# A change to a kernel

A Trainium2 kernel in raw Bass. Each change is traced through the code before it is run; then its result is given, and at the end why.

## The inputs

From the reference program:

~~~python
kernel_name = 'mk_decoder_postln_d1_seqx_r4_331bc4'
~~~

The reference program's inputs, by name, type and shape:

~~~text
x: float32 [16, 112, 1024]
ctx_4096: float32 [16, 375, 1024]
L0_attn_Wqkv: float32 [1024, 768]
L0_attn_bqkv: float32 [768]
L0_attn_Wo: float32 [256, 1024]
L0_attn_bo: float32 [1024]
L0_xattn_Wq: float32 [1024, 1024]
L0_xattn_bq: float32 [1024]
L0_xattn_Wk: float32 [1024, 1024]
L0_xattn_bk: float32 [1024]
L0_ffn_gate_qweight: int32 [128, 2752]
L0_ffn_gate_scales: float32 [8, 2752]
L0_ffn_gate_qzeros: int32 [8, 344]
L0_ffn_gate_g_idx: int32 [1024]
L0_ffn_up_qweight: int32 [128, 2752]
L0_ffn_up_scales: float32 [8, 2752]
L0_ffn_up_qzeros: int32 [8, 344]
L0_ffn_up_g_idx: int32 [1024]
L0_ffn_down_qweight: int32 [344, 1024]
L0_ffn_down_scales: float32 [21, 1024]
L0_ffn_down_qzeros: int32 [21, 128]
L0_ffn_down_g_idx: int32 [2752]
~~~

## The kernel

This version passes the check below. Parts that the changes do not touch are left out, as marked.

~~~python
from contextlib import ExitStack
import numpy as np
import concourse.bass as bass
from concourse import mybir
F32 = mybir.dt.float32
F16 = mybir.dt.float16
BF16 = mybir.dt.bfloat16
I32 = mybir.dt.int32
U32 = mybir.dt.uint32
ALU = mybir.AluOpType
ACT = mybir.ActivationFunctionType
AX = mybir.AxisListType
RMAX = bass.bass_isa.ReduceOp.max
P = 128
EPS = 1e-5
PASSES = ((0, 0), (0, 1), (1, 0))
def decoder_layer(nc, t_in, out):
    x_d, ctx_d = t_in["x"], t_in["ctx_4096"]
    NB, S, D = x_d.shape
# ... lines 20 to 24 left out
    KC = D // P
    HC = HD // P
    GB = 4
    NG = NB // GB
    TG = GB * S
    NT = NB * S
    NI = -(-FF // P)
    FP = NI * P
    LASTC = FF - (NI - 1) * P
    TT = NT // P
    HALF = 512
    CP = [min(P, CTX - c * P) for c in range(-(-CTX // P))]
# ... lines 37 to 39 left out
    NP = 4
    NF = NT // 2
    OPS = 7
# ... lines 43 to 49 left out
    h_d = nc.dram_tensor("h_scratch", (TT, P, NI, 2, P), F16).ap()
# ... lines 51 to 54 left out
    with ExitStack() as ctx:
# ... lines 56 to 59 left out
        ARENA = 203 * 1024
        arena = sb("arena", [P, ARENA // 4], F32)
        def carve(byte, shape, dt):
            size = {F32: 4, I32: 4, U32: 4, F16: 2, BF16: 2}[dt]
            n = int(np.prod(shape)) * size
            assert byte % 4 == 0 and n % 4 == 0 and byte + n <= ARENA, (byte, n)
            v = arena[:, byte // 4:(byte + n) // 4]
            if dt is not F32:
                v = v.bitcast(dt)
            if len(shape) == 2:
                v = v.rearrange("p (a b) -> p a b", b=shape[1])
            elif len(shape) == 3:
                v = v.rearrange("p (a b c) -> p a b c", b=shape[1], c=shape[2])
            elif len(shape) == 4:
                v = v.rearrange("p (a b c d) -> p a b c d", b=shape[1], c=shape[2], d=shape[3])
            return v
        at_x2t = 0
        at_tab = at_x2t + KC * NT * 4
        at_rest = at_tab + 4 * 2 * D + 2 * FP + 2 * 2 * D
# ... lines 79 to 88 left out
        x2t = carve(at_x2t, [2, KC, NT], F16)
        wk = carve(at_x2t, [KC, D], F32)
        wq = [carve(at_x2t + KC * D * 4 + i * KC * P * 4, [KC, P], F32) for i in range(2)]
# ... lines 92 to 133 left out
        flat = [t_in[f"L0_ffn_{m}_scales"].shape[0] * t_in[f"L0_ffn_{m}_scales"].shape[1] // P
# ... lines 135 to 151 left out
        sel_w = carve(at_xb + 2 * sum(NX) + 2, [FP], BF16)
        assert at_xb + 2 * sum(NX) + 2 + 2 * FP <= at_tab
        SUMS = KC * NT * 4
# ... lines 155 to 161 stand in the diff
        qw = [[carve(at_f + (s * 2 + m) * 4 * P, [P], U32) for m in range(2)] for s in range(2)]
        at_f += 16 * P
        wbuf_d = carve(at_f, [D], F32)
# ... lines 165 to 171 stand in the diff
        h_f = carve(at_f, [TG], F32)
        g_a = [carve(at_f + (1 + i) * TG * 4, [TG], F32) for i in range(2)]
        g_b, g_c, g_d = [carve(at_f + (3 + i) * TG * 4, [TG], F32) for i in range(3)]
        g_act = g_a[0]
        up_c = wf32[:, D:D + TG]
# ... lines 177 to 193 stand in the diff
        yf = [carve(at_x2t + (2 + i) * D * 4, [D], F32) for i in range(2)]
        ident = sb("ident", [P, P], F32)
        ones = sb("ones", [P, 1], F32)
# ... lines 197 to 205 left out
        bqc, bkc, v2, v2s, c0 = col("bqc", KC), col("bkc", KC), col("v2", KC), col("v2s", KC), col("c0")
# ... lines 207 to 223 left out
        psum = ctx.enter_context(nc.psum_tensor("psum", [P, 8 * 512], F32))
        bk = [psum[:, i * 512:(i + 1) * 512] for i in range(8)]
# ... lines 226 to 242 left out
        s_x1o = [sem(f"x1_parts_out{i}") for i in range(2)]; s_x1t = [sem(f"x1T_pair{q}_in") for q in range(NB // 2)]
# ... lines 244 to 260 left out
        s_wk = sem("wk_in"); s_wq = [sem(f"wq_in{i}") for i in range(2)]
# ... lines 262 to 277 left out
        s_z = sem("no_low_part"); s_wh = sem("weights_hi_ready"); s_wl = sem("weights_lo_ready")
# ... lines 279 to 285 left out
        s_pr, PR0 = s_qk, 2 * HC * NG
# ... lines 287 to 293 left out
        s_tt, TT0 = s_xs[0:2], 16 * NG
# ... lines 295 to 301 left out
        NGATHER = 3 * NI - 1
        def down_no(i):
            if isinstance(i, int) and i >= NI - 2:
                return NGATHER - NI + i
            return 3 * i + 4
        def is_last(i):
            return isinstance(i, int) and i == NI - 1
        def chunk_in(n, c):
            return (32 if c == CC - 1 else 16) * (n + 1)
        def known(n, limit):
            return isinstance(n, int) and n < limit
# ... lines 313 to 326 left out
        def _(dve):
# ... lines 328 to 335 left out
            def norm_stats(y, k, summed, first):
                n = y.shape[0]
                for h in range(2):
                    dve.wait_ge(summed, first + h)
                    dve.bn_stats(st[0:n, 6 * h:6 * h + 6], y[:, h * HALF:(h + 1) * HALF]).then_inc(s_st, 1)
# ... lines 341 to 345 left out
            def x1_lo(n, b):
                dve.wait_ge(s_x1h, n + 1)
                dve.scalar_tensor_tensor(x1p[0:S, b % 2, 1, :], yo[0:S, b % 2, :], XS, x1p[0:S, b % 2, 0, :],
                                         ALU.mult, ALU.subtract).then_inc(s_x1l, 1)
            def norm_apply(y, k, done):
                n = y.shape[0]
                dve.wait_ge(s_rstd, k + 1)
                dve.tensor_scalar(y, y, mv[0:n, 0:1], rstd[0:n, :], ALU.subtract, ALU.mult).then_inc(done, 1)
            def x_lo(g, places):
                for k in places:
                    c = KC - 1 - k
                    dve.wait_ge(s_xh, KC * g + k + 1)
                    dve.scalar_tensor_tensor(xtp[:, 1, c, :], bk[xt_bank[k % 4]][:, 0:TG], fx, xtp[:, 0, c, :],
                                             ALU.mult, ALU.subtract).then_inc(s_xl, 1)
# ... lines 360 to 388 left out
            def self_attention(g, more, beside=()):
# ... lines 390 to 419 left out
                for c in range(HC):
                    dve.wait_ge(s_oh, HC * g + c + 1)
                    dve.scalar_tensor_tensor(otp[:, 1, c, :], bk[3 - c][:, 0:TG], fo, otp[:, 0, c, :], ALU.mult,
                                             ALU.subtract).then_inc(s_ol, 1)
# ... lines 424 to 429 left out
                for b in range(GB):
# ... lines 431 to 435 left out
                    for h in range(2):
                        cols = slice(h * HALF, (h + 1) * HALF)
                        dve.wait_ge(s_w, 2 * n + h + 1)
                        dve.scalar_tensor_tensor(yo[0:S, b % 2, cols], bk[4 + 2 * (b % 2) + h][0:S, :], ko[0:S, :],
                                                 xr[0:S, b % 2, cols], ALU.mult, ALU.add).then_inc(s_y, 1)
# ... lines 441 to 567 left out
            for k in range(KC):
                c = KC - 1 - k
                dve.wait_ge(s_wph, k + 1)
                dve.scalar_tensor_tensor(wqp[:, c, 1, :], wqkv[:, c, :], fww[:, 0:1], wqp[:, c, 0, :], ALU.mult,
                                         ALU.subtract).then_inc(s_wpl, 1)
# ... lines 573 to 606 left out
            def context_largest(n):
                dve.wait_ge(s_cr, n + 1)
                dve.tensor_reduce(pwc, rows_of_max[0 if known(n, 2) else 1], AX.X, ALU.max).then_inc(s_cf, 1)
# ... lines 610 to 622 left out
            def context_lo(n, b, c):
                dve.wait_ge(s_ch, CC * n + c + 1)
                dve.scalar_tensor_tensor(cxp[b % 2][0:CP[c], c, 1, :], cx[0:CP[c], c, :], fc[0:CP[c], b:b + 1],
                                         cxp[b % 2][0:CP[c], c, 0, :], ALU.mult, ALU.subtract).then_inc(s_cl, 1)
# ... lines 627 to 632 left out
            def add_attended(n, b):
# ... lines 634 to 640 left out
                dve.wait_ge(s_yout[b % 2], 16 * NB // 2 + slot_fills(n, b))
                if not known(n, 2):
                    dve.wait_ge(s_lo, n - 1)
                for h in range(2):
                    cols = slice(h * HALF, (h + 1) * HALF)
                    dve.wait_ge(s_at, 2 * n + h + 1)
                    dve.scalar_tensor_tensor(y[:, cols], bk[6 + h][0:S, :], rc3[0:S, b:b + 1],
                                             xr3[0:S, b % 2, cols], ALU.mult, ALU.add).then_inc(s_y3, 1)
# ... lines 649 to 680 left out
            def largest_of_m(lo, hi, to):
                dve.wait_ge(s_me, 2 + hi)
# ... lines 683 to 716 left out
            for c in reversed(range(KC)):
                dve.wait_ge(s_mh, KC - c)
                dve.scalar_tensor_tensor(mp[:, c, 1, :], m32[:, c, :], fm, mp[:, c, 0, :], ALU.mult,
                                         ALU.subtract).then_inc(s_ml, 1)
# ... lines 721 to 731 left out
            def masked(q, kind, s, e):
                if kind < 2:
                    w = wf32[:, kind * D:(kind + 1) * D]
                    dve.wait_ge(s_qw[s], 32 * (e + 1))
                    if not isinstance(q, int) or q >= 2:
                        dve.wait_ge(s_wh, q - 1)
                        dve.wait_ge(s_wl, q - 1)
# ... lines 739 to 742 left out
                else:
                    w = wbuf_d
                    dve.wait_ge(s_qd, 16 * (NI + 1) if is_last(e) else 16 * (e + 1))
                    dve.tensor_scalar(w.bitcast(U32), w.bitcast(U32), nib.bitcast(U32), 15,
                                      ALU.logical_shift_right, ALU.bitwise_and).then_inc(s_dq, 1)
            def scaled(q, kind, done=None):
# ... lines 749 to 756 left out
                dve.tensor_tensor(w, w.bitcast(U32), zeros, ALU.subtract).then_inc(s_dq, 1)
                dve.wait_ge(s_dq, 2 * q + 2)
                dve.tensor_tensor(w, w, scales, ALU.mult).then_inc(s_wf if done is None else done, 1)
            def dequant(q, kind, s, e):
                masked(q, kind, s, e)
                scaled(q, kind)
            def weight_sums(q, j):
# ... lines 764 to 771 left out
                dve.tensor_tensor(s2, s1, g1, ALU.subtract).then_inc(s_cmb, 1)
                dve.wait_ge(s_cmb, count + 3)
                dve.tensor_tensor(s4, g2, s2, ALU.subtract).then_inc(s_wf, 1)
            def hidden_f32(i, p, up, gate):
                n = LASTC if is_last(i) else P
# ... lines 777 to 781 left out
            def hidden_lo(i, p):
                n = LASTC if is_last(i) else P
                t, u, first = half_of(p, i)
                if first:
                    dve.wait_ge(s_ho[u], 32 * (i + 1))
                dve.wait_ge(s_hh, 4 * i + p + 2)
                cols = slice(t * TG, (t + 1) * TG)
                dve.tensor_tensor(h_st[0:n, 1, cols], h_f[0:n, :], h_st[0:n, 0, cols], ALU.subtract).then_inc(s_hl, 1)
            def hidden(i, t):
                if is_last(i):
# ... lines 792 to 794 left out
                hidden_f32(i, t, up_c if is_last(i) else bk[2 + t % 2][:, 0:TG], g_act)
                hidden_lo(i, t)
            def sum_lo(p, i):
                dve.wait_ge(s_th, TH0 + 2 * p + 2 - i)
                dve.scalar_tensor_tensor(xabp[i][0:S, 1, :].rearrange("p (c q) -> p c q", c=KC),
                                         xab[i][0:S, :].rearrange("p (q c) -> p c q", c=KC), XF,
                                         xabp[i][0:S, 0, :].rearrange("p (c q) -> p c q", c=KC),
# ... lines 802 to 827 stand in the diff
                dve.wait_ge(s_ad, AD0 + 7 * v + k)
            def six(v, b, bank):
# ... lines 830 to 849 left out
            def mixed_chunk(i, s, e):
                q = 3 * i + 2
                last = known(i, NI)
                v = 2 * (i - NP)
# ... lines 854 to 873 left out
                dequant(down_no(i), 2, s, i)
# ... lines 875 to 883 left out
            dequant(0, 0, 0, 0)
            dequant(1, 1, 0, 0)
# ... lines 886 to 891 stand in the diff
            mixed_chunk(NI - 2, 0, NI // 2 - 1)
            chunk(NI - 1, 1, NI // 2 - 1, False)
            with dve.Fori(0, TT // 2) as e:
                for s in range(2):
# ... lines 896 to 898 left out
                    for c in range(2):
                        cols = slice(c * HALF, (c + 1) * HALF)
                        dve.wait_ge(s_d, 2 * tile + c + 1)
                        dve.scalar_tensor_tensor(yf[s][:, cols], bk[2 * s + c], inv_d, xf[s][:, cols],
# ... lines 903 to 906 left out
        def _(pool):
# ... lines 908 to 947 left out
            pool.wait_ge(s_wk, 48)
            pool.memset(acc_v, 0.0).then_inc(s_pv, 1)
            pool.tensor_tensor(pc, bqc, bkc, ALU.mult).then_inc(s_pv, 1)
# ... lines 951 to 954 left out
            def m_chunk(e, i):
                m = 2 * e + i
                pool.wait_ge(s_wq[i], 16 * (e + 1))
                pool.tensor_tensor(part.rearrange("p (c x) -> p c x", c=KC), wq[i],
                                   bkc.unsqueeze(2).to_broadcast([P, KC, P]), ALU.mult).then_inc(s_uc, 1)
                for k, w in enumerate((D // 2, D // 4, D // 8)):
                    pool.wait_ge(s_uc, 4 * m + k + 1)
                    to = part[:, 0:w] if w > P else acc_u[:, bass.ds(m * P, P)]
                    pool.tensor_tensor(to, part[:, 0:w], part[:, w:2 * w], ALU.add).then_inc(s_uc, 1)
                pool.wait_ge(s_uc, 4 * m + 4)
                pool.tensor_tensor(part, wk[:, bass.ds(m, 1), :].rearrange("p o d -> p (o d)"),
                                   bqc[:, bass.ds(m, 1)].to_broadcast([P, D]), ALU.mult).then_inc(s_pu, 1)
# ... lines 967 to 973 left out
            def g_lo(k, y, q):
                t = slice(q * 2 * S, (q + 1) * 2 * S)
                pool.wait_ge(s_ge, k + 1)
                pool.tensor_tensor(gtp[:, 1, y, t], g_f, gtp[:, 0, y, t], ALU.subtract).then_inc(s_gl, 1)
            def x2_lo(n):
                pool.wait_ge(s_hi, n + 1)
                pool.tensor_tensor(x2p[0:S, 1, :], x2f[0:S, :], x2p[0:S, 0, :], ALU.subtract).then_inc(s_lo, 1)
            def cross_attention(g, more):
                for b, n, has in batches(g, more):
                    if not known(n, 1):
                        inverse_std(NB + n - 1, S)
# ... lines 985 to 987 left out
                    if not known(n, 1):
# ... lines 989 to 999 left out
            def low_part_of_last(q):
                pool.wait_ge(s_wl, q)
                pool.memset(wds[1][LASTC:P, 1, :], 0.0).then_inc(s_z, 1)
                pool.wait_ge(s_z, 1)
                pool.wait_ge(s_wh, q + 1)
# ... lines 1005 to 1012 stand in the diff
                    ins = pool.tensor_tensor(wds[s][:, 1, :], wbuf_d, wds[s][:, 0, :], ALU.subtract)
                elif sums:
                    low_of_operands(s, 4, OPS)
# ... lines 1016 to 1018 left out
                ins.then_inc(s_wl, 1)
            for m in range(2):
                low_part(m, 0, m)
            inverse_std(2 * NB - 1, S)
            x2_lo(NB - 1)
            def row_sums(p):
                (one1, one2), (two1, two2) = [
                    [x[0:S, :].rearrange("p (q c) -> p q c", c=KC)[:, :, h * KC // 2:(h + 1) * KC // 2] for h in range(2)]
                    for x in xab]
                pool.wait_ge(s_tx, TX0 + 32 * (p + 1))
                pool.tensor_tensor(two2, two2, two1, ALU.subtract).then_inc(s_tb, 1)
                pool.tensor_tensor(two1, two1, one1, ALU.subtract).then_inc(s_tb, 1)
                pool.wait_ge(s_tb, TB0 + 4 * p + 2)
                pool.tensor_tensor(one1, two2, one1, ALU.add).then_inc(s_tb, 1)
                pool.wait_ge(s_tb, TB0 + 4 * p + 3)
# ... lines 1034 to 1041 stand in the diff
                    low_part_of_last(down_no(i))
                else:
                    low_part(down_no(i), s, 2)
            def mixed_chunk(i, s):
                low_part(3 * i + 2, 1 - s, 0)
                if not known(i, NI):
                    low_part(3 * i + 3, 1 - s, 1, True)
                low_part(down_no(i), s, 2)
            for i in range(NP):
                chunk(i, i % 2, True)
            with pool.Fori(NP // 2, NI // 2 - 1) as e:
# ... lines 1053 to 1059 left out
        def _(act):
            act.sem_inc(s_me, 2)
            def x_hi(g, places):
                for k in places:
                    act.wait_ge(s_xt, KC * g + k + 1)
                    act.activation(xtp[:, 0, KC - 1 - k, :], bk[xt_bank[k % 4]][:, 0:TG], ACT.Identity, scale=fx).then_inc(s_xh, 1)
            def x1_hi(n, b, filled):
                act.wait_ge(s_n, n + 1)
                act.wait_ge(s_x1o[b % 2], 16 * filled)
                act.activation(x1p[0:S, b % 2, 0, :], yo[0:S, b % 2, :], ACT.Identity, scale=XS).then_inc(s_x1h, 1)
            def self_attention(g, more):
# ... lines 1071 to 1077 left out
                if known(g, 1):
                    act.wait_ge(s_wf1, T["fwo"])
                    for c in range(HC):
                        act.activation(wop[:, c, 0, :], wo[:, c, :], ACT.Identity, scale=fww[:, 1:2]).then_inc(s_woh, 1)
# ... lines 1082 to 1088 left out
                for c in range(HC):
                    act.wait_ge(s_o, HC * g + c + 1)
                    act.activation(otp[:, 0, c, :], bk[3 - c][:, 0:TG], ACT.Identity, scale=fo).then_inc(s_oh, 1)
# ... lines 1092 to 1098 left out
            for k in range(KC):
# ... lines 1100 to 1102 left out
                act.activation(wqp[:, c, 0, :], wqkv[:, c, :], ACT.Identity, scale=fww[:, 0:1]).then_inc(s_wph, 1)
# ... lines 1104 to 1108 left out
            wq_v = t_in["L0_xattn_Wq"].rearrange("(p c) x -> p c x", c=KC)
            def m_chunk(e, i, more):
                act.wait_ge(s_m, 2 * e + i + 1)
                if more:
                    act.wait_ge(s_uc, 4 * (2 * e + i) + 1)
                    act.dma_start(wq[i], wq_v[:, :, bass.ds((2 * e + 2 + i) * P, P)]).then_inc(s_wq[i], 16)
                act.activation(m32[:, bass.ds(2 * e + i, 1), :].rearrange("p a b -> p (a b)"),
                               psum[:, i * 1024:(i + 1) * 1024], ACT.Identity).then_inc(s_me, 1)
# ... lines 1117 to 1129 left out
            def x2_hi(n, b):
                act.wait_ge(s_n, NB + n + 1)
# ... lines 1132 to 1139 left out
                act.activation(x2p[0:S, 0, :], x2f[0:S, :], ACT.Identity).then_inc(s_hi, 1)
# ... lines 1141 to 1174 left out
            act.activation(v2, bk[6][:, 0:KC], ACT.Identity)
            act.activation(c0[0:S, :], bk[6][0:S, KC:KC + 1], ACT.Identity).then_inc(s_v2e, 1)
            act.wait_ge(s_fs, T["fm"])
            act.wait_ge(s_me, KC + 2)
            for c in reversed(range(KC)):
                if c < KC - 2:
                    act.wait_ge(s_ml, KC - 2 - c)
                act.activation(mp[:, c, 0, :], m32[:, c, :], ACT.Identity, scale=fm).then_inc(s_mh, 1)
# ... lines 1183 to 1191 left out
            g_out(KC, 0, 1)
            cross_attention(0, True)
            with act.Fori(1, NG - 1) as g:
# ... lines 1195 to 1202 stand in the diff
                    if stored is not None:
                        act.wait_ge(s_wds[s], WS0 + 16 * stored)
                    act.activation(wds[s][:, 0, :], wbuf_d, ACT.Identity).then_inc(s_wh, 1)
                else:
                    high_of_operands(s, 2 * kind, 2 * kind + 2).then_inc(s_wh, 1)
            def silu(p, gate, n=P):
                act.activation(gate[0:n, :], gate[0:n, :], ACT.Silu, scale=inv_g[0:n, :]).then_inc(s_si, 1)
            def hidden_hi(i, p):
                n = LASTC if is_last(i) else P
                t, u, first = half_of(p, i)
                if first:
                    act.wait_ge(s_ho[u], 32 * (i + 1))
                act.wait_ge(s_hf, 4 * i + p + 3)
                act.activation(h_st[0:n, 0, t * TG:(t + 1) * TG], h_f[0:n, :], ACT.Identity).then_inc(s_hh, 1)
            def hidden(i, t):
                joint = is_last(i)
                n = LASTC if joint else P
                act.wait_ge(s_gp, 4 * (i if i < NP else NP) + t + 1)
                act.wait_ge(s_hf, 4 * i + t + 2)
                act.activation(g_act[0:n, :], bk[t % 2][0:n, 0:TG], ACT.Silu, scale=inv_g[0:n, :]).then_inc(s_si, 1)
                if joint:
                    act.activation(up_c[0:n, :], bk[t % 2][P - n:P, 0:TG], ACT.Identity).then_inc(s_uo, 1)
                hidden_hi(i, t)
            def sum_hi(p, i):
                act.wait_ge(s_tb, TB0 + 4 * p + 4 - 2 * i)
                if p:
                    act.wait_ge(s_tt[i], TT0 + 16 * p)
                act.activation(xabp[i][0:S, 0, :].rearrange("p (c q) -> p c q", c=KC),
                               xab[i][0:S, :].rearrange("p (q c) -> p c q", c=KC), ACT.Identity,
                               scale=XF).then_inc(s_th, 1)
            def high_sums(q, s):
                act.wait_ge(s_wf, q + 1)
                high_of_operands(s, 4, OPS)
                high_of_operands(s, 2, 4).then_inc(s_wh, 1)
            def chunk(i, s, more):
                q = 3 * i + 2
# ... lines 1239 to 1261 stand in the diff
                act.activation(g_a[b], bank[0], ACT.Identity).then_inc(s_cp, 1)
            def mixed_chunk(i, s, e):
                q = 3 * i + 2
                last = known(i, NI)
                v = 2 * (i - NP)
                first_copied(i, v, 0, mixed_banks(s, 0))
                high_part(q, 1 - s, 0)
# ... lines 1269 to 1278 left out
                high_part(down_no(i), s, 2, e)
# ... lines 1280 to 1285 left out
            for m in range(2):
                high_part(m, 0, m)
# ... lines 1288 to 1296 left out
        def _(pe):
            def transposed_rows(g, places):
                for k in places:
# ... lines 1300 to 1304 left out
                    for b in range(GB):
                        mm = pe.transpose(bk[xt_bank[k % 4]][:, b * S:(b + 1) * S], xs[0:S, b, KC - 1 - k::KC],
                                          ident[0:S, 0:S])
                    mm.then_inc(s_xt, 1)
            def product(out, pairs, last=None):
                for k, (a, r) in enumerate(pairs):
                    mm = pe.matmul(out, a, r, start=(k == 0), stop=(k == len(pairs) - 1))
                return mm
            pe.wait_ge(s_const, 4)
            def self_attention(g, more):
                pe.wait_ge(s_xl, KC * (g + 1))
                if known(g, 1):
                    for c in reversed(range(KC)):
                        pe.wait_ge(s_wpl, KC - c)
                        for f in range(2):
                            for w, a in PASSES:
                                mm = pe.matmul(bk[2 + f][:, 0:TG], wqp[:, c, w, f * P:(f + 1) * P], xtp[:, a, c, :],
                                               start=(c == KC - 1 and (w, a) == PASSES[0]),
                                               stop=(c == 0 and (w, a) == PASSES[-1]))
                            if c == 0:
                                mm.then_inc(s_qk, 1)
# ... lines 1326 to 1338 left out
                for b in range(GB):
                    t = slice(b * S, (b + 1) * S)
                    mm = product(bk[2][0:S, t], [(qkt[:, c, t], qkt[:, HC + c, t]) for c in range(HC)])
                mm.then_inc(s_s, 1)
                for b in range(1, GB):
                    mm = v_rows(b)
                    if b % 2:
                        mm.then_inc(s_v, 1)
                pe.wait_ge(s_p, g + 1)
                pe.wait_ge(s_ve, 2 * g + 1)
                for b in range(GB):
                    mm = pe.transpose(bk[4][0:S, b * S:(b + 1) * S], pr[0:S, b, :], ident[0:S, 0:S])
                mm.then_inc(s_pt, 1)
# ... lines 1352 to 1355 left out
                for c in range(HC):
                    for b in range(GB):
                        mm = product(bk[3 - c][:, b * S:(b + 1) * S],
                                     [(v_sb[0:S, b, c * P:(c + 1) * P], pt[0:S, b, :])])
                    mm.then_inc(s_o, 1)
# ... lines 1361 to 1386 left out
            pe.wait_ge(s_wk, 48)
            def m_chunk(e, i):
                pe.wait_ge(s_wq[i], 16 * (e + 1))
                pe.wait_ge(s_me, 2 * e + i + 1)
                for h in range(2):
                    mm = product(bk[2 * i + h], [(wq[i][:, c, :], wk[:, c, h * HALF:(h + 1) * HALF])
                                                 for c in range(KC)])
                mm.then_inc(s_m, 1)
# ... lines 1395 to 1412 left out
            for h in range(2):
                mm = pe.matmul(psum[0:S, 2048 + h * HALF:2048 + (h + 1) * HALF], ones[:].to_broadcast([P, S]),
                               acc_u[:, h * HALF:(h + 1) * HALF], start=True, stop=True)
            mm.then_inc(s_ub, 1)
# ... lines 1417 to 1429 left out
            def probs_t(n):
# ... lines 1431 to 1433 left out
                for r in range(CC):
                    mm = pe.transpose(bk[4][0:CP[r], r * P:r * P + S], sp_[0:S, r * P:r * P + CP[r]],
                                      ident[0:S, 0:S])
                mm.then_inc(s_pt3, 1)
# ... lines 1438 to 1463 left out
            for c in reversed(range(KC)):
                pe.wait_ge(s_ml, KC - c)
                for y in range(2):
                    for w, a in PASSES:
                        mm = pe.matmul(bk[2 + y][:, 0:2 * S], mp[:, c, w, y * P:(y + 1) * P], x1t[:, a, c, 0:2 * S],
                                       start=(c == KC - 1 and (w, a) == PASSES[0]),
                                       stop=(c == 0 and (w, a) == PASSES[-1]))
                    if c == 0:
                        mm.then_inc(s_g, 1)
# ... lines 1473 to 1480 left out
            def gather_strips(q, pieces):
                free_banks(q)
                for j in range(8):
                    r, k = j % 4, j // 4
                    rows_ = slice(32 * r, 32 * r + 32)
                    out = psum[:, 2048 + 512 * r + 256 * k:2048 + 512 * r + 256 * k + 256]
                    for m, table, lo, hi in pieces:
                        to, of = out, table[rows_, m, :]
                        if hi - lo < P:
                            to = out.rearrange("p (h c) -> p h c", h=2)[:, :, lo:hi]
                            of = of.rearrange("p (h c) -> p h c", h=2)[:, :, 0:hi - lo]
                        mm = pe.matmul(to, sel[m][rows_, k, :], of, start=True, stop=True)
                mm.then_inc(s_ga, 1)
# ... lines 1494 to 1499 left out
            def gather_down(q, i):
                pe.wait_ge(s_sc, 16 * (i + 1))
                free_banks(q)
                for h in range(2):
                    for k, base in enumerate((2048, 3072)):
                        rows_ = slice(64 * k, 64 * k + 64)
                        mm = pe.matmul(psum[:, base + h * HALF:base + (h + 1) * HALF], selc[rows_, :],
                                       tab_d[rows_, h * HALF:(h + 1) * HALF], start=True, stop=True)
                mm.then_inc(s_ga, 1)
            def chunk(i, s, e, more):
                pe.wait_ge(s_wl, max(3 * i, 1))
                joint = is_last(i)
                for t in range(4):
                    cols = slice(t * TG, (t + 1) * TG)
                    if t == 3:
                        pe.wait_ge(s_x2t, 16 * NB)
                    pe.wait_ge(s_hf, 4 * i + t + 1)
                    for m, done in ((0, s_gp), (1, s_up))[:1 if joint else 2]:
# ... lines 1518 to 1530 stand in the diff
                cols = slice(b * TG, (b + 1) * TG)
                if name in ("X11", "X21", "X22"):
                    k, t = "12".index(name[1]), "12".index(name[2])
                    return x2t[:, a, k * KC // 2 + c, t * NF + b * TG:t * NF + (b + 1) * TG]
                i, k = dict(T2=(0, 0), T4=(0, 1), T1=(1, 0), T3=(1, 1))[name]
# ... lines 1536 to 1542 stand in the diff
                for b in range(2):
                    v = 2 * (i - NP) + b
# ... lines 1545 to 1550 stand in the diff
                        if last:
                            gather_last(3 * i + 2, 1 - s, e + s)
                        else:
                            gather_gu(3 * i + 2, 0, 1 - s, e + s)
                        pe.wait_ge(s_wl, 3 * i + 1)
                    pe.wait_ge(s_ad, AD0 + 7 * v - 2)
                    seventh(bank[1], s, "S2", "T2", b)
                    if b == 1:
                        gather_down(down_no(i), i)
# ... lines 1560 to 1571 left out
            pe.wait_ge(s_y3, 2 * NB)
# ... lines 1573 to 1575 left out
            gather_gu(1, 1, 0, 0)
            pe.wait_ge(s_x2t, 16 * (NB - GB))
            for i in range(NP):
# ... lines 1579 to 1591 stand in the diff
                    pe.wait_ge(s_ht[1], 16)
                elif not known(tile, 2):
                    pe.wait_ge(s_ht[s], 16 * (e + s))
                for c in range(2):
                    if known(tile, 2):
                        pe.wait_ge(s_hf, 4 * NI + 2 if s or c else 4 * NI + 1)
                    else:
                        pe.wait_ge(s_y5, 2 * (tile - 2) + c + 1)
                    cols = slice(c * HALF, (c + 1) * HALF)
                    for i in range(NI):
# ... lines 1602 to 1610 stand in the diff
            for s in range(2):
                down_tile(s, s, 0)
            with pe.Fori(1, TT // 2) as e:
# ... lines 1614 to 1616 left out
        def _(sp):
            wqkv_v = t_in["L0_attn_Wqkv"].rearrange("(p c) f -> p c f", c=KC)
# ... lines 1619 to 1623 left out
            with nc.allow_non_contiguous_dma(reason="short bias columns"):
                sp.dma_start(bqk, t_in["L0_attn_bqkv"][0:2 * HD].rearrange("(c p) -> p c", p=P)).then_inc(s_bias, 16)
            sp.dma_start(vb_b, t_in["L0_attn_bqkv"][2 * HD:3 * HD].partition_broadcast(P)).then_inc(s_bias, 16)
            for m, name in enumerate(("gate", "up", "down")):
                sp.dma_start(s_all[:, at_fl[m]:at_fl[m + 1]], t_in[f"L0_ffn_{name}_scales"].rearrange(
                    "g n -> (g n)").rearrange("(p c) -> p c", p=P)).then_inc(s_tin[0], 16)
                zeros = t_in[f"L0_ffn_{name}_qzeros"].rearrange("g n -> (g n)").bitcast(U32)
                index = t_in[f"L0_ffn_{name}_g_idx"]
# ... lines 1632 to 1635 left out
                    sp.dma_start(qz[1], zeros.rearrange("(p c) -> p c", p=P)).then_inc(s_tin[0], 16)
                    sp.dma_start(x_int[1][0:64, :], index.rearrange("(p c) -> p c", p=64)).then_inc(s_tin[0], 16)
            sp.dma_start(wo, t_in["L0_attn_Wo"].rearrange("(c p) n -> p c n", p=P)).then_inc(s_wo, 16)
# ... lines 1639 to 1650 stand in the diff
                    sp.dma_start(xs[0:S, b, :], rows(x_rows, g * GB + b)).then_inc(s_xs[b], 16)
            def store_parts(n, s):
                sp.wait_ge(s_x1l, n + 1)
# ... lines 1654 to 1658 left out
            def self_attention(g, rows_next, more):
                if rows_next:
                    load_group(g + 2)
                for b in range(GB):
                    if more or b + 2 < GB:
                        sp.wait_ge(s_y, 2 * (g * GB + b + 1))
                        sp.dma_start(xr[0:S, b % 2, :], rows(x_rows, g * GB + b + 2)).then_inc(s_xr[b % 2], 16)
                    sp.wait_ge(s_n, g * GB + b + 1)
                    sp.dma_start(rows(x1_d, g * GB + b), yo[0:S, b % 2, :]).then_inc(s_yout[b % 2], 16)
# ... lines 1668 to 1673 stand in the diff
            sp.wait_ge(s_t, T["idx"])
            for m in range(2):
                sp.dma_start(idx_d[m * D:(m + 1) * D].rearrange("(p c) -> p c", p=P),
# ... lines 1677 to 1698 left out
            for i in range(2):
                sp.wait_ge(s_yout[i], 16 * (NB // 2 + 1))
# ... lines 1701 to 1723 left out
            for i in range(2):
                sp.wait_ge(s_x1o[i], 16 * (NB // 2 + 1))
# ... lines 1726 to 1741 left out
            def store_x2(n, s):
                sp.wait_ge(s_n, NB + n + 1)
# ... lines 1744 to 1748 left out
            def cross_attention(g, more):
                for b, n, has in batches(g, more):
# ... lines 1751 to 1765 left out
                    if not has(1):
                        sp.wait_ge(s_l, NB)
# ... lines 1768 to 1776 left out
            def load_chunk(i, s, w):
                for m, name in enumerate(("gate", "up")):
                    to = qw[s][m][:, 0:w] if w == P else qw[s][0][:, m * w:(m + 1) * w]
                    sp.dma_start(to, t_in[f"L0_ffn_{name}_qweight"][:, bass.ds(i * P, w)].bitcast(
                        U32)).then_inc(s_qw[s], 16)
                for r in range(4):
                    for lo, hi in ((0, 3 * GU), (3 * GU, 4 * GU)):
                        at = 0 if lo == 0 else P
                        sp.dma_start(tabc[s][32 * r + lo:32 * r + hi, :, at:at + w],
                                     tabr_d[:, lo:hi, bass.ds(i * P, w)].rearrange("m g c -> g m c")).then_inc(s_tc[s], 16)
# ... lines 1787 to 1790 left out
            def load_down(i, w):
                rows8 = t_in["L0_ffn_down_qweight"][bass.ds(i * (P // 8), w // 8), :]
                for at in range(0, P, w):
                    sp.dma_start(wbuf_d.bitcast(I32)[at:at + w, :], rows8.unsqueeze(1).to_broadcast([w // 8, 8, D])
                                 ).then_inc(s_qd, 16)
                sp.dma_start(selc, seld_d[bass.ds(i, 1)].rearrange("o q c -> q (o c)")).then_inc(s_sc, 16)
            def load_first_tile():
                sp.wait_ge(s_ho[0], 32 * NI)
                sp.dma_start(ht[0][:, 0:NI - 1], h_d[0, :, 0:NI - 1]).then_inc(s_h0, 16)
            def store_wd(i, s):
                sp.dma_start(wd_d[bass.ds(i, 1)].rearrange("o p x -> p (o x)"),
# ... lines 1802 to 1809 stand in the diff
                    sp.wait_ge(s_tl, TL0 + 2 * p)
                for i in range(2):
                    sp.dma_start(xab[i][0:S, :], rows(x2_d, p + i * NB // 2)).then_inc(s_tx, 16)
            def load_sums(p, i):
                sp.wait_ge(s_tl, TL0 + 2 * p + 2 - i)
                sp.dma_start_transpose(xsum[i].rearrange("p l k t -> p (l k) t")[:, :, p * S:(p + 1) * S],
                                       xabp[i][0:S, :, :].rearrange("p l d -> p (l d)")).then_inc(s_tt[i], 16)
            def store_h(i, u):
                half = slice(u * TT // 2, (u + 1) * TT // 2)
                for l in range(2):
                    of = h_st[:, l, u * NT // 2:(u + 1) * NT // 2].rearrange("p (t c) -> p t c", c=P)
                    to = h_d[half, :, bass.ds(i, 1), l, :].rearrange("t p o c -> p t (o c)")
                    if is_last(i):
                        of, to = of[0:LASTC], h_d[half, l * LASTC:(l + 1) * LASTC, NI - 1, 0, :].rearrange("t p c -> p t c")
                    sp.dma_start(to, of).then_inc(s_ho[u], 16)
            def chunk(i, s, w_down, w_next):
                parts = NGATHER - 1 if is_last(i) else 3 * i + 2
                sp.wait_ge(s_wf, parts)
                sp.wait_ge(s_wh, parts)
                sp.wait_ge(s_wl, parts)
                if 1 <= i < NI - 1:
                    store_wd(i - 1, 1 - s)
                load_down(i, w_down)
                if w_next:
# ... lines 1834 to 1859 stand in the diff
                sp.wait_ge(s_wh, parts)
                sp.wait_ge(s_wl, parts)
# ... lines 1862 to 1871 left out
            store_x2(NB - 1, (NB - 1) % 2)
            load_x2t(NB - 1)
            for i in range(2):
                sp.wait_ge(s_yout[i], 16 * (NB + 1))
            sp.wait_ge(s_selo, 16)
# ... lines 1877 to 1882 stand in the diff
            mixed_chunk(NI - 4, 0, P)
            mixed_chunk(NI - 3, 1, LASTC)
# ... lines 1885 to 1895 stand in the diff
                most = (2 * NI - 1) * P
                sp.dma_start(ht[s].rearrange("p i l c -> p (i l c)")[:, 0:most],
# ... lines 1898 to 1919 left out
_INS = ["x", "ctx_4096", "L0_attn_Wqkv", "L0_attn_bqkv", "L0_attn_Wo", "L0_attn_bo",
        "L0_xattn_Wq", "L0_xattn_bq", "L0_xattn_Wk", "L0_xattn_bk"] + [
    f"L0_ffn_{m}_{p}" for m in ("gate", "up", "down") for p in ("qweight", "scales", "qzeros", "g_idx")]
def kernel(**inputs):
# ... lines 1924 to 1928 left out
    arrays, t_in = {}, {}
    for name in _INS:
        a = _np.ascontiguousarray(inputs[name])
        arrays[f"in_{name}"] = a
        t_in[name] = nc.dram_tensor(f"in_{name}", a.shape, _mybir.dt.from_np(a.dtype), kind="ExternalInput").ap()
# ... lines 1934 to 1937 left out
~~~

## The check

Each version is built for the chip and then run in the instruction-level simulator with its race detector on. The run must end, and the outputs must be finite and agree with the reference within bounds. A version can fail by a data race, a semaphore race, a deadlock, NaN or inf, wrong values, a read of memory that it has not written, or a refusal by the build. The simulator fills memory that was never written with NaN and refuses most reads of bytes that still belong to an earlier tile.

## Change 1, to the kernel above

~~~diff
--- before.py
+++ after.py
@@ -155,7 +155,7 @@
         xsum = [carve(at_rest + i * SUMS // 2, [2, KC, NF], F16) for i in range(2)]
         at_f = at_rest + SUMS
         wgu = [None, None]
-        wgu[0] = carve(at_f, [2, 4 * OPS, P], F16)
+        wgu[0] = carve(at_f, [4 * OPS, 2, P], F16)
         at_f += OPS * 8 * P * 2
         wf32 = carve(at_f, [OPS * HALF], F32)
         at_f += OPS * HALF * 4
@@ -165,7 +165,8 @@
         at_f += 4 * D
         h_st = carve(at_f, [2, NT], F16)
         at_f += NT * 4
-        wgu[1] = carve(at_f, [2, 4 * OPS, P], F16)
+        wgu[1] = carve(at_f, [4 * OPS, 2, P], F16)
+        at_spare = at_f + 8 * D
         at_f += OPS * 8 * P * 2
         wds = [carve(at_f + i * 4 * D, [2, D], F16) for i in range(2)]
         at_f += 8 * D
@@ -177,17 +178,18 @@
         assert at_f + 6 * TG * 4 <= ARENA
         at_pair = at_tab + 28 * P + 2 * D
         xab = [carve(at_pair + i * 4 * D, [D], F32) for i in range(2)]
-        xabp = [carve(ARENA - 4 * D, [2, D], F16), carve(at_pair + 8 * D, [2, D], F16)]
+        xabp = [carve(at_spare, [2, D], F16), carve(at_pair + 8 * D, [2, D], F16)]
         assert at_pair + 12 * D <= at_rest
         NWT = 14
-        wdt = carve(at_rest, [NWT, 2, D], F16)
+        wdt = [carve(at_rest + (1 - k) * SUMS // 2, [NWT // 2, 2, D], F16) for k in range(2)]
         wdb = carve(at_x2t + 16 * D, [NI - 2 - NWT, 2, D], F16)
         assert NWT * 4 * D <= SUMS and 16 * D + (NI - 2 - NWT) * 4 * D <= at_tab
-        WD_GROUPS = ((0, 5), (5, 10), (10, NWT), (NWT, NWT + 3), (NWT + 3, NI - 2))
-        def wd_in(i):
-            if i >= NI - 2:
-                return wds[i % 2]
-            return wdt[:, i] if i < NWT else wdb[:, i - NWT]
+        WD_GROUPS = ((0, 4), (4, 7), (7, 11), (11, NWT), (NWT, NWT + 3), (NWT + 3, NI - 2))
+        def wd_in(lo, hi):
+            if lo >= NWT:
+                return wdb[:, lo - NWT:hi - NWT]
+            k, first = lo // (NWT // 2), lo // (NWT // 2) * (NWT // 2)
+            return wdt[k][:, lo - first:hi - first]
         ht = [carve(at, [NI, 2, P], F16) for at in (at_pair, at_rest + SUMS)]
         assert NI * 4 * P <= at_rest - at_pair and NI * 4 * P <= OPS * 8 * P * 2
         xf = [carve(at_x2t + i * D * 4, [D], F32) for i in range(2)]
@@ -802,26 +804,26 @@
                                          ALU.mult, ALU.subtract).then_inc(s_tl, 1)
             def chunk(i, s, e, more):
                 q = 3 * i + 2
+                if 1 <= i < NP:
+                    for k in (1, 0):
+                        sum_lo(2 * i - 1, k)
                 hidden(i, 0)
                 if more:
                     dequant(q, 0, 1 - s, e + s)
-                    sum_lo(2 * i, 1)
                 hidden(i, 1)
                 if more:
                     masked(q + 1, 1, 1 - s, e + s)
                     scaled(q + 1, 1, s_cmb if mixed(i + 1) else None)
                     if mixed(i + 1):
                         weight_sums(q + 1, i + 1)
-                    sum_lo(2 * i, 0)
-                if is_last(i):
-                    dequant(down_no(i), 2, s, i)
+                    for k in (1, 0):
+                        sum_lo(2 * i, k)
                 hidden(i, 2)
                 if not is_last(i):
                     dequant(down_no(i), 2, s, i)
-                    sum_lo(2 * i + 1, 1)
                 hidden(i, 3)
-                if not is_last(i):
-                    sum_lo(2 * i + 1, 0)
+                if is_last(i):
+                    dequant(down_no(i), 2, s, i)
             def product_in(v, k):
                 dve.wait_ge(s_pr, PR0 + 7 * v + k)
             def summed(v, k):
@@ -886,6 +888,8 @@
             normalise(NB - 1, (NB - 1) % 2)
             for i in range(NP):
                 chunk(i, i % 2, i // 2, True)
+            for k in (1, 0):
+                sum_lo(2 * NP - 1, k)
             with dve.Fori(NP // 2, NI // 2 - 1) as e:
                 for s in range(2):
                     mixed_chunk(2 * e + s, s, e)
@@ -1005,8 +1009,9 @@
                 pool.tensor_tensor(wds[1][0:LASTC, 1, :], wbuf_d[0:LASTC, :], wds[1][0:LASTC, 0, :],
                                    ALU.subtract).then_inc(s_wl, 1)
             def low_of_operands(s, lo, hi):
-                dst = wgu[s][:, :, lo * 4:hi * 4, :].rearrange("p l c n -> p l (c n)")
-                return pool.tensor_tensor(dst[:, 1, :], wf32[:, lo * HALF:hi * HALF], dst[:, 0, :], ALU.subtract)
+                dst = wgu[s][:, lo * 4:hi * 4, :, :]
+                return pool.tensor_tensor(dst[:, :, 1, :], wf32[:, lo * HALF:hi * HALF].rearrange("p (c n) -> p c n", n=P),
+                                          dst[:, :, 0, :], ALU.subtract)
             def low_part(q, s, kind, sums=False):
                 pool.wait_ge(s_wh, q + 1)
                 if kind == 2:
@@ -1034,8 +1039,8 @@
                 pool.tensor_tensor(one2, one2, one1, ALU.subtract).then_inc(s_tb, 1)
             def chunk(i, s, more):
                 if more:
+                    row_sums(2 * i)
                     low_part(3 * i + 2, 1 - s, 0)
-                    row_sums(2 * i)
                     low_part(3 * i + 3, 1 - s, 1, mixed(i + 1))
                     row_sums(2 * i + 1)
                 if is_last(i):
@@ -1195,8 +1200,8 @@
                 cross_attention(g, True)
             cross_attention(NG - 1, False)
             def high_of_operands(s, lo, hi):
-                return act.activation(wgu[s][:, 0, lo * 4:hi * 4, :].rearrange("p c n -> p (c n)"),
-                                      wf32[:, lo * HALF:hi * HALF], ACT.Identity)
+                return act.activation(wgu[s][:, lo * 4:hi * 4, 0, :],
+                                      wf32[:, lo * HALF:hi * HALF].rearrange("p (c n) -> p c n", n=P), ACT.Identity)
             def high_part(q, s, kind, stored=None):
                 act.wait_ge(s_wf, q + 1)
                 if kind == 2:
@@ -1239,23 +1244,23 @@
                 hidden(i, 0)
                 if more:
                     high_part(q, 1 - s, 0)
-                    sum_hi(2 * i, 1)
                 hidden(i, 1)
                 if more:
+                    for k in (1, 0):
+                        sum_hi(2 * i, k)
                     if mixed(i + 1):
                         high_sums(q + 1, 1 - s)
                     else:
                         high_part(q + 1, 1 - s, 1)
-                    sum_hi(2 * i, 0)
-                if is_last(i):
-                    high_part(down_no(i), s, 2, i // 2)
                 hidden(i, 2)
                 if not is_last(i):
                     high_part(down_no(i), s, 2, i // 2 if i > 1 else None)
-                    sum_hi(2 * i + 1, 1)
                 hidden(i, 3)
-                if not is_last(i):
-                    sum_hi(2 * i + 1, 0)
+                if is_last(i):
+                    high_part(down_no(i), s, 2, i // 2)
+                else:
+                    for k in (1, 0):
+                        sum_hi(2 * i + 1, k)
             def first_copied(i, v, b, bank):
                 act.wait_ge(s_pr, PR0 + 7 * v + 1)
                 act.wait_ge(s_hf, 4 * i + 2 * b)
@@ -1518,13 +1523,13 @@
                         if t == 0 and m == 1:
                             pe.wait_ge(s_wl, max(3 * i, 1) + 1)
                         product(bk[2 * m + t % 2][:, 0:TG],
-                                [(wgu[s][:, w, m * KC + c, :], x2t[:, a, c, cols])
+                                [(wgu[s][:, m * KC + c, w, :], x2t[:, a, c, cols])
                                  for c in range(KC) for w, a in PASSES]).then_inc(done, 1)
                     if t == 0 and more:
                         gather_gu(3 * i + 2, 0, 1 - s, e + s)
                     if t == 1 and more:
                         gather_gu(3 * i + 3, 1, 1 - s, e + s)
-                    if t == (1 if joint else 2):
+                    if t == (3 if joint else 2):
                         gather_down(down_no(i), i)
             WEIGHTS = dict(G1=0, G2=1, S3=2, U2=3, S1=4, S2=5, S4=6)
             def rows_operand(name, a, c, b):
@@ -1536,7 +1541,7 @@
                 return xsum[i][:, a, k * KC // 2 + c, cols]
             def seventh(out, s, weights, rows_, b):
                 at = 4 * WEIGHTS[weights]
-                product(out, [(wgu[s][:, w, at + c, :], rows_operand(rows_, a, c, b))
+                product(out, [(wgu[s][:, at + c, w, :], rows_operand(rows_, a, c, b))
                               for c in range(KC // 2) for w, a in PASSES]).then_inc(s_pr, 1)
             def mixed_chunk(i, s, e):
                 last = known(i, NI)
@@ -1545,6 +1550,9 @@
                     bank = mixed_banks(s, b)
                     if b == 0:
                         pe.wait_ge(s_wl, 3 * i)
+                    else:
+                        for k in range(2):
+                            pe.wait_ge(s_tt[k], TT0 + 8 * NB)
                     pe.wait_ge(s_ad, AD0 + 7 * v - 5)
                     seventh(bank[0], s, "G1", "X11", b)
                     if b == 0:
@@ -1579,13 +1587,12 @@
                 chunk(i, i % 2, i // 2, True)
             pe.wait_ge(s_hf, 4 * NP + 2)
             for i in range(2):
-                pe.wait_ge(s_tt[i], TT0 + 8 * NB)
+                pe.wait_ge(s_tt[i], TT0 + 4 * NB)
             with pe.Fori(NP // 2, NI // 2 - 1) as e:
                 for s in range(2):
                     mixed_chunk(2 * e + s, s, e)
             mixed_chunk(NI - 2, 0, NI // 2 - 1)
             chunk(NI - 1, 1, NI // 2 - 1, False)
-            pe.wait_ge(s_wl, NGATHER)
             pe.wait_ge(s_h0, 32)
             def down_tile(tile, s, e):
                 if known(tile, 2) and s == 1:
@@ -1602,9 +1609,12 @@
                         for k, (lo, hi) in enumerate(WD_GROUPS):
                             if known(tile, 1) and c == 0 and i == lo:
                                 pe.wait_ge(s_wdl[k], WL0 + 16)
+                        if known(tile, 1) and c == 0 and i == NI - 1:
+                            pe.wait_ge(s_wl, NGATHER)
+                        weights = wds[i % 2] if i >= NI - 2 else wd_in(i, i + 1)[:, 0]
                         passes = PASSES if i < NI - 1 else ((0, 0), (1, 0))
                         for w, a in passes:
-                            mm = pe.matmul(bk[2 * s + c], ht[s][:, i, a, :], wd_in(i)[:, w, cols],
+                            mm = pe.matmul(bk[2 * s + c], ht[s][:, i, a, :], weights[:, w, cols],
                                            start=(i == 0 and (w, a) == PASSES[0]),
                                            stop=(i == NI - 1 and (w, a) == passes[-1]))
                     mm.then_inc(s_d, 1)
@@ -1639,12 +1649,6 @@
             sp.dma_start(bo_b, t_in["L0_attn_bo"].partition_broadcast(P)).then_inc(s_bo, 16)
             for n in range(2):
                 sp.dma_start(xr[0:S, n, :], rows(x_rows, n)).then_inc(s_xr[n], 16)
-            sp.dma_start(bqc, t_in["L0_xattn_bq"].rearrange("(p c) -> p c", c=KC)).then_inc(s_wk, 16)
-            sp.dma_start(bkc, t_in["L0_xattn_bk"].rearrange("(p c) -> p c", c=KC)).then_inc(s_wk, 16)
-            sp.dma_start(wk, t_in["L0_xattn_Wk"].rearrange("(p c) y -> p c y", c=KC)).then_inc(s_wk, 16)
-            wq_v = t_in["L0_xattn_Wq"].rearrange("(p c) x -> p c x", c=KC)
-            for i in range(2):
-                sp.dma_start(wq[i], wq_v[:, :, i * P:(i + 1) * P]).then_inc(s_wq[i], 16)
             def load_group(g):
                 sp.wait_ge(s_xt, KC * g)
                 for b in range(GB):
@@ -1668,6 +1672,12 @@
                     if b or not known(g, 1):
                         store_parts(g * GB + b - 1, (b + 1) % 2)
             load_group(1)
+            sp.dma_start(bqc, t_in["L0_xattn_bq"].rearrange("(p c) -> p c", c=KC)).then_inc(s_wk, 16)
+            sp.dma_start(bkc, t_in["L0_xattn_bk"].rearrange("(p c) -> p c", c=KC)).then_inc(s_wk, 16)
+            sp.dma_start(wk, t_in["L0_xattn_Wk"].rearrange("(p c) y -> p c y", c=KC)).then_inc(s_wk, 16)
+            wq_v = t_in["L0_xattn_Wq"].rearrange("(p c) x -> p c x", c=KC)
+            for i in range(2):
+                sp.dma_start(wq[i], wq_v[:, :, i * P:(i + 1) * P]).then_inc(s_wq[i], 16)
             self_attention(0, True, True)
             with sp.Fori(1, NG - 2) as g:
                 self_attention(g, True, True)
@@ -1802,8 +1812,7 @@
                              wds[s].rearrange("p l d -> p (l d)")).then_inc(s_wds[s], 16)
             def load_wd(k):
                 lo, hi = WD_GROUPS[k]
-                to = wdt[:, lo:hi] if hi <= NWT else wdb[:, lo - NWT:hi - NWT]
-                sp.dma_start(to.rearrange("p i l d -> p i (l d)"),
+                sp.dma_start(wd_in(lo, hi).rearrange("p i l d -> p i (l d)"),
                              wd_d[lo:hi].rearrange("i p x -> p i x")).then_inc(s_wdl[k], 16)
             def load_pair(p):
                 if p:
@@ -1834,26 +1843,30 @@
                     load_chunk(i + 2, s, w_next)
                 if i < NP:
                     load_pair(2 * i)
-                    for k in (1, 0):
-                        load_sums(2 * i, k)
-                    load_pair(2 * i + 1)
+                    if i:
+                        for k in (1, 0):
+                            load_sums(2 * i - 1, k)
                 if is_last(i):
-                    sp.wait_ge(s_pr, PR0 + 14 * (NI - 1 - NP))
-                    load_first_tile()
                     for k in range(2):
                         sp.wait_ge(s_wds[k], WS0 + 16 * (NI // 2 - 1))
-                    for k in range(3):
-                        load_wd(k)
+                    sp.wait_ge(s_pr, PR0 + 14 * (NI - 1 - NP) - 3)
+                    load_wd(0)
+                    load_first_tile()
                 for u in range(2):
                     sp.wait_ge(s_hh, 4 * i + 2 * u + 3)
                     sp.wait_ge(s_hl, 4 * i + 2 * u + 3)
                     store_h(i, u)
+                    if u == 0 and i < NP:
+                        load_pair(2 * i + 1)
+                        for k in (1, 0):
+                            load_sums(2 * i, k)
                     if u == 0 and is_last(i):
                         sp.wait_ge(s_ho[0], 32 * (NI + 1))
                         sp.dma_start(ht[0][:, NI - 1, 0], h_d[0, :, NI - 1, 0]).then_inc(s_h0, 16)
-                if i < NP:
-                    for k in (1, 0):
-                        load_sums(2 * i + 1, k)
+                        load_wd(1)
+                        sp.wait_ge(s_pr, PR0 + 14 * (NI - 1 - NP))
+                        for k in range(2, 4):
+                            load_wd(k)
             def mixed_chunk(i, s, w_next):
                 parts = 3 * i + 2
                 sp.wait_ge(s_wf, parts)
@@ -1877,6 +1890,8 @@
             sp.wait_ge(s_x2t, 16 * NB)
             for i in range(NP):
                 chunk(i, i % 2, P, P)
+            for k in (1, 0):
+                load_sums(2 * NP - 1, k)
             with sp.Fori(NP // 2, NI // 2 - 2) as e:
                 for s in range(2):
                     mixed_chunk(2 * e + s, s, P)
@@ -1885,11 +1900,9 @@
             mixed_chunk(NI - 2, 0, 0)
             chunk(NI - 1, 1, LASTC, 0)
             sp.wait_ge(s_gp, 4 * (NP + 1))
-            for k in range(3, 5):
+            for k in range(4, 6):
                 load_wd(k)
             sp.wait_ge(s_hl, 4 * NI + 1)
-            sp.wait_ge(s_wl, NGATHER)
-            sp.wait_ge(s_wh, NGATHER)
             for u in range(2):
                 sp.wait_ge(s_ho[u], 32 * (NI + 1))
             def load_tile(tile, s):
~~~

### Trace

1. The hunks in order.
- `wgu[0]`, `wgu[1]`: the layout goes from `[2, 28, P]` to `[28, 2, P]`; `at_spare` is 8*D bytes into `wgu[1]`.
- `xabp[0]` moves to `at_spare`; `wdt` is split into two halves over `xsum`, swapped; `WD_GROUPS` has six entries; `wd_in` takes a range.
- DVE `chunk`: `sum_lo` and the last `dequant` move; `sum_lo(7, k)` is added after the loop.
- Pool: `low_of_operands` is strided; `row_sums(2 * i)` comes first.
- ACT: `high_of_operands` is strided; `sum_hi` and the last `high_part` move.
- PE: weight indices, the last `gather_down` at t=3, `s_tt` waits split, the `s_wl` wait moves into `down_tile`.
- SP: `wk`/`wq` loads later; `load_sums`, `load_pair`, `load_wd` and the first tile reordered; two final waits removed.

2. Layout. One index holds 2*128*2 = 512 bytes, and 28 of them give 14336 = `OPS * 8 * P * 2`. With D = 1024 and KC = 8, a plain chunk uses indices 0..15, bytes 0..8191. `at_spare` covers 8192..12287, indices 16..23, so plain chunks 1 and 3 never touch `xabp[0]`. Readers use `wgu[s][:, m * KC + c, w, :]` and `[:, at + c, w, :]`, and writers put 0 or 1 in the same third axis. The ACT and Pool operands are partition plus two free dims, both 8 (or 12) by 128, dtypes as before. The layout agrees everywhere printed.

3. Who next writes indices 16..27 of `wgu[1]`? Chunk 4 uses `wgu[0]`; chunk 5's operands go to `wgu[1]` during mixed chunk 4, by `high_sums` with `high_of_operands(s, 4, OPS)`. The last reader of `xabp[0]` is the transpose `load_sums(7, 0)`, completed by `s_tt[0]` at TT0+128. PE used to wait for that before every mixed product; now it waits TT0+64 first and TT0+128 at b=1. Can ACT write before it? In mixed chunk 4 ACT first runs `first_copied(i, v, 0, ...)` and `high_part(q, 1 - s, 0)`, which writes indices 0..7 only. The position of `high_sums` lies in lines left out (1269 to 1278). If it follows ACT's wait for the first b=1 product, PE's TT0+128 wait orders it. The PE gather for q+1 must precede `gather_down` at b=1, so it lies in the left-out tail of the b=0 pass and gives no such order itself. This stays open, neither a proven race nor closed.

4. Values of the split waits. There are NB = 16 batches, and pairs p = 0..7 each fill S columns of `xsum`. With TG = 4*S, b=0 needs p = 0..3, TT0+64 = TT0 + `4 * NB`; b=1 needs p = 4..7, TT0+128. Could p=4's DMA fill p=3's count? `load_sums(4, i)` waits on `s_tl`, which follows `s_th`, and `sum_hi(4, i)` waits `s_tt[i]` at TT0+64 first. So p=4 is issued only after p=3 has landed. The Trainium skill's warning about two DMAs in flight on one semaphore does not bite.

5. Cycle in the sums? Take chunk 1. SP tops with `load_pair(2)`, needing TL0+4, i.e. `sum_lo(1, ·)`. DVE does that first in chunk 1; ACT did `sum_hi(1, ·)` at the end of chunk 0; Pool did `row_sums(1)` after `load_pair(1)`, which SP issued after `s_hh`, `s_hl` >= 3 and TL0+2. TL0+2 is `sum_lo(0, ·)`, before DVE's `hidden(0, 2)`, and needs ACT's `sum_hi(0, ·)`, which follows ACT's `hidden(0, 1)`, and `row_sums(0)`, now first in Pool. ACT's `sum_hi(2, ·)` waits TT0+32, from `load_sums(1, ·)` at SP's chunk 1 top. Last: `sum_hi(7)` ends ACT's chunk 3, DVE's `sum_lo(7)` and SP's `load_sums(7)` stand after the loops, before mixed chunk 4. No cycle. `xab` is refilled only after `s_tl` of the earlier pair, so both reads are over.

6. Down weights over the sums. `NWT * 4 * D` = 57344 <= SUMS, and each half holds 7*4096 = 28672 <= SUMS/2. `wdt[0]` overlays `xsum[1]`, `wdt[1]` overlays `xsum[0]`. Groups (0,4), (4,7), (7,11), (11,14) do not straddle 7. `load_wd(0)` waits for all but three products: the last three must not read T1 or T3 (i=1). Their order is left out; printed lines show only G1/X11 and S2/T2 first. `load_wd(1)` has no later product wait, so it rests on the same fact; 2 and 3 wait for all 14*(NI-1-NP). The source stores are covered by `s_wds` at WS0+16*(NI/2-1), NI-2 stores on two semaphores. The semaphore list `s_wdl` must have six entries; its declaration is left out.

7. PE's moved `s_wl` wait. It now stands before i = NI-1, yet i = NI-2 reads `wds[0]`. Its low part is q = `down_no(NI - 2)` = 3NI-3, complete at count 3NI-2. In the joint chunk PE waits only 3NI-3, since the m=1 pass never runs. Is the read unordered? PE also waits `s_h0` >= 32, whose DMAs SP issues after waiting `s_wf`, `s_wh` and `s_wl` at `NGATHER - 1` = 3NI-2. That closes it. `wds[1]` has its own NGATHER wait.

8. Last chunk. PE gathers into banks 4..7 at t=3; DVE dequantises after `hidden(3)`, ACT raises `s_wh` after that, then Pool its low part. PE's `down_tile(0)` uses bank 0 after `s_hf` 4NI+1 (hidden 2 done) and bank 1 after 4NI+2 (hidden 3 done). Nothing in hidden 2 or 3 needs the last down weights, so no cycle. `wbuf_d` is separate from `wf32`, where `up_c` lies.

9. Removed SP waits on NGATHER. `load_tile` fills `ht[1]`, `NI * 4 * P` <= 14336 bytes, inside `wgu[0]`, and `load_x2` fills `xf` in `x2t`. The last down part touches `wbuf_d`, `wds[1]` and banks 4..7, none of them there. `s_gp` at 4*(NP+1) covers the last `x2t` product. Nothing needed those waits.

10. `ht[0]` is filled three products earlier. It lies from `at_pair`. The older order also filled it before the final `gather_down` was guaranteed done, so `tab_d` and `selc` were not in it; the table gathers for chunk NI-1 precede the second product of b=1. The store it reads waits `s_ho[0]` >= 32*NI, unchanged.

11. `wk`, `wq` loads behind `load_group(1)`: that waits `s_xt` >= KC, from PE's transposes of group 0. PE waits `s_wk` only after self-attention. `s_wq` counts start from the same two loads. No cycle is visible.

12. Weighing. Every count that can be formed agrees, and the removed waits are replaced by `s_h0` or not needed. The riskiest new access is the ACT write of `wgu[1]` indices 16..23 against the transpose of `xabp[0]`; the only printed line that can order it is the b=1 wait on `TT0 + 8 * NB`, through a left-out position of `high_sums`. Next come the product order behind the `- 3` and the length of `s_wdl`. No printed line shows a fault, so the forecast is a pass, with a data race as the main alternative.

Verdict before the run: it passes the check (chance of passing: 70 in 100).

### Result

The version passed the check. It also gave the right result on a Trainium2 chip.

## Why change 1 passed

A near version failed with a data race:

~~~text
RaceCondition: Single-core race (core 0)
WRITE(arena) without proper synchronization with prior op READ(arena) that updates xs_in0 to 80, but this WRITE only waited on xs_in0 >= 64. The prior op is SDMA packets on HWDGE queue of SP (qSPDynamicHW) engines 0,1,2,3,4,5,6,7,8,9,10,11,12,13,14,15 (#326 on engine 0).
Prior Instruction I-11166 :  SP DmaTransposeAnt wait:S[wo_hi_ready]>=4 out=[dt.float16@arena_set+37632:[[103936, 128], [896, 16], [1, 112]]] in=[dt.float16@arena_set+95488:[[103936, 112], [1, 2048]]] tile_src_rows=16 tile_src_cols=128  update:S[xs_in0]+=16
[cut]
~~~

From that version to this one:

~~~diff
--- before.py
+++ after.py
@@ -167,5 +167,5 @@
         at_f += NT * 4
         wgu[1] = carve(at_f, [4 * OPS, 2, P], F16)
-        at_spare = at_f + 16 * D
+        at_spare = at_f + 8 * D
         at_f += OPS * 8 * P * 2
         wds = [carve(at_f + i * 4 * D, [2, D], F16) for i in range(2)]
~~~

The risky access is the new home of `xabp[0]`. It is read by an SP transpose while the FFN pipeline runs, so whatever shares its bytes must stay unwritten until that read ends. `at_spare = at_f + 8 * D` keeps it at bytes 8*D to 12*D of `wgu[1]`, whose size is 14*D (14336). In the new layout the plain chunks use only indices 0 to 15, bytes 0 to 8*D.

The near version used `at_f + 16 * D`, past that end. `wds` starts at 14*D, so `xabp[0]` covered `wds[0][:, 1, :]` and `wds[1][:, 0, :]`. The message fits. From its output to its input is 95488 - 37632 = 57856 fp16 elements, 115712 bytes. The code gives 99328 bytes from `xsum[0]` to `wgu[1]`, plus 16384. The count 80 is TT0+16, so the reader is `load_sums(0, 0)`. The WRITE is not named. Likely it is Pool's `low_part(down_no(0), 0, 2)`, which writes `wds[0][:, 1, :]` with no printed wait that covers that transpose.

The rule comes from the message, taken for a compute write over bytes that an SP DMA reads: it needs a wait that covers the DMA's completion. The Trainium skill's DMA page agrees that only the full increment shows completion. The later reuse of indices 16 to 23 by `high_sums` depends partly on left-out lines; the simulator found no race there.

The trace in hindsight. The forecast was right. Step 2 decided it, placing `xabp[0]` at 8192..12287, clear of plain operands and inside the 14336 bytes.

Step 6 is false in "`load_wd(1)` has no later product wait". It follows `sp.wait_ge(s_hh, 4 * i + 2 * u + 3)` with u=0 in the last chunk. ACT's `hidden` there first waits `s_gp` at 4*NP+1 and 4*NP+2, from PE products issued after every mixed product. Only `load_wd(0)` rests on the product order behind `- 3`.

Steps 3 and 6 rested on left-out lines: the place of `high_sums`, the product order and the length of `s_wdl`. The result settles the last, and shows no race in the simulator for the other two. The passing chip run gave right values but does not prove those orders.

To carry over. When a DMA's source buffer is moved into spare bytes of a carved arena, add its offset and size against the end of the host buffer, then find for each later writer of those bytes a wait that covers the DMA's completion.
